# Linear attention, softmax attention and a batch-normalised sigmoid recurrence over tokens

A Trainium2 kernel in raw Bass, and a series of changes to it. Each change is traced through the code, then its result is given.

The batch is worked in `R` = 4 rounds, each holding four images of 256 tokens with their channels stacked on 128 partitions. TensorE does the products and transposes in eight PSUM banks that are reused by hand, ScalarE takes exponentials, sigmoids and PSUM copies, Vector takes reductions and normalisations, and GpSimd takes powers and part of the elementwise work. The recurrence runs as 64 chunks side by side, each with up to 12 warm-up steps and 4 kept steps, in two chains that alternate between TensorE and ScalarE. Neighbouring chunks are then compared, and a step-by-step loop recomputes the output if they disagree. Every order between engines, and on Vector, GpSimd and ScalarE also within the engine, comes from counted semaphores such as `s_wx`, `s_bnst` and `s_dve`; idle matmuls from `keep_awake` fill waits on TensorE.

## The inputs

The reference program's inputs, by name, type and shape:

~~~text
x: float32 [16, 16, 16, 32]
L0_conv_w_qkv: float32 [32, 384]
L0_conv_w_out: float32 [128, 32]
L0_conv_b_out: float32 [32]
L0_conv_g_ln: float32 [32]
L0_conv_b_ln: float32 [32]
L1_attn_Wq: float32 [32, 32]
L1_attn_Wk: float32 [32, 32]
L1_attn_Wv: float32 [32, 32]
L1_ffn_W: float32 [32, 32]
L1_ffn_V: float32 [32, 32]
L1_ffn_gamma: float32 [32]
L1_ffn_beta: float32 [32]
~~~

## The kernel

This version passes the check below. Parts that the changes do not touch are left out, as marked.

~~~python
from contextlib import ExitStack
import numpy as np
import concourse.bass as bass
from concourse import mybir
ALU = mybir.AluOpType
ACT = mybir.ActivationFunctionType
F32 = mybir.dt.float32
BF16 = mybir.dt.bfloat16
I32 = mybir.dt.int32
AX_X = mybir.AxisListType.X
P = 128
def conv_attn_rnn(nc, x, w_qkv, w_out, b_out, g_ln, b_ln, w_q, w_k, w_v, w_ffn, v_ffn, gamma, beta, out):
    B, HH, WW, C = x.shape
    T = HH * WW
    G = P // C
    R = B // G
    HALVES = T // P
    HEADS = w_out.shape[0] // C
    TW = HALVES * P
    TB = G * HALVES
    ATTN_SCALE = float(C) ** -0.5
    MASKED = -1e30
    EPS = 1e-5
    assert (P, G, R, HALVES, HEADS) == (128, 4, 4, 2, 4)
    STRIDE = 4
    CHUNKS = T // STRIDE
    WARM = 12
    LEAD = -(-WARM // STRIDE)
    STEPS = WARM + STRIDE
    CHAINS = 2
    RPC = R // CHAINS
    KEEP = {"inputs": 6, "input 1": 1, "input 2": 2, "value weights": 2,
            "queries 0": 2, "queries 1": 1, "keys 0": 2, "keys 1": 1,
            "projection 1": 3, "weights 0": 3, "turn 2": 3, "projection 2": 2,
            "second turns": 15, "second turn": 3, "batch statistics": 4, "scan": 9}
    AGREE = 2.0 ** -20
    with ExitStack() as ctx:
        def sb(name, shape, dt=F32):
            return ctx.enter_context(nc.sbuf_tensor(name, shape, dt))
        def sem(name):
            return ctx.enter_context(nc.semaphore(name))
        bank = [ctx.enter_context(nc.psum_tensor(f"bank{i}", [P, 512], F32)) for i in range(8)]
        x_tok = sb("x_tok", [P, HALVES, R, G, C])
        wqk4 = sb("wqk4", [P, 2 * P])
        wqk4_b = sb("wqk4_b", [P, 2 * P], BF16)
        wout_sb = sb("wout_sb", [P, C])
        wout_sum = sb("wout_sum", [P, 1])
        wout_c = sb("wout_c", [P, C])
        wout_bd = sb("wout_bd", [P, HEADS, C])
        wv_t = sb("wv_t", [P, C])
        proj = sb("proj", [C + 1, P + 1])
        brow = sb("brow", [C + 1, C])
# ... lines 53 to 64 left out
        table_in = sb("table_in", [P, 1])
        idle_b = sb("idle_b", [P, 512], BF16)
        ident = sb("ident", [P, P])
        ident_b = sb("ident_b", [P, P], BF16)
# ... lines 69 to 192 left out
        s_pv = sem("s_pv")
        s_pvT = sem("s_pvT")
        s_pvk = sem("s_pvk")
        s_attn = sem("s_attn")
        s_T2 = sem("s_T2")
        s_tn2T = sem("s_tn2T")
        s_wx = sem("s_wx")
        s_wxS = sem("s_wxS")
        s_bnst = sem("s_bnst")
        s_bnin = sem("s_bnin")
        s_bnsc = sem("s_bnsc")
        s_bnp = sem("s_bnp")
        s_bnve = sem("s_bnve")
        s_bnrs = sem("s_bnrs")
        s_wxn = sem("s_wxn")
        s_pre = [sem(f"s_pre{c}") for c in range(CHAINS)]
        s_y = [sem(f"s_y{c}") for c in range(CHAINS)]
        s_yT = sem("s_yT")
        s_fin = sem("s_fin")
        s_stored = sem("s_stored")
        s_worst = sem("s_worst")
        s_votes = sem("s_votes")
        s_flag = sem("s_flag")
        s_mm = sem("s_mm")
        s_state = sem("s_state")
        s_kept = sem("s_kept")
        def place(s):
            at = (s - WARM) // STRIDE
            return (s - WARM) % STRIDE, at, max(0, -at)
        def step_by_step(engine):
            engine.wait_ge(s_flag, 1)
            return engine.If(engine.value_load(again[0:1, 0:1], min_val=0, max_val=P) > 0)
# ... lines 225 to 227 left out
        vbank = [bank[7], bank[7], bank[7], bank[5]]
        wbank = [bank[4], bank[4], bank[4], bank[7]]
        def neg_banks(r):
            return (bank[7], bank[7]) if r == 0 else (bank[5], bank[5])
        block = ctx.enter_context(nc.Block())
        @block.sync
        def _(sp):
            def load(r):
                for h in range(HALVES):
                    sp.dma_start(x_tok[:, h, r],
                                 x.rearrange("b (h q) w c -> h (q w) b c", h=HALVES)[h, :, G * r:G * (r + 1)])\
                        .then_inc(s_x[r], 16)
            load(0)
            sp.dma_start(w_raw[:, 0:3 * P], w_qkv).then_inc(s_wraw, 16)
            load(1)
            load(2)
            sp.dma_start(wout_sb[:], w_out).then_inc(s_wout, 16)
            sp.dma_start(brow[C:C + 1, :], b_out.rearrange("(a c) -> a c", a=1)).then_inc(s_wout, 16)
            load(3)
            sp.dma_start(gln_bc[:], g_ln.partition_broadcast(P)).then_inc(s_lnp, 16)
            sp.dma_start(bln_bc[:], b_ln.partition_broadcast(P)).then_inc(s_lnp, 16)
            for n, w in enumerate((w_q, w_k, w_v, w_ffn, v_ffn)):
                sp.dma_start(w_raw[:, 3 * P + n * C:3 * P + (n + 1) * C], w).then_inc(s_wsmall, 16)
            for n, w in enumerate((gamma, beta)):
                at = 3 * P + 5 * C + n
                sp.dma_start(w_raw[:, at:at + 1], w.rearrange("(c a) -> c a", a=1)).then_inc(s_wsmall, 16)
            def store(time):
                for r in range(R):
                    sp.wait_ge(s_fin, time * R + r + 1)
                    sp.dma_start(out.rearrange("b (h q) w c -> (q w) (b h) c", h=HALVES)[:, TB * r:TB * (r + 1)],
                                 out_tok[:, r].rearrange("p g h c -> p (g h) c")).then_inc(s_stored, 16)
            store(0)
            with step_by_step(sp):
                store(1)
                sp.wait_ge(s_stored, 2 * 16 * R)
            sp.wait_ge(s_stored, 16 * R)
        @block.gpsimd
        def _(pool):
            count = [0]
            def link(ins):
                count[0] += 1
                ins.then_inc(s_pool, 1)
                pool.wait_ge(s_pool, count[0])
            def select(t, op, fill, base, pattern, mult=1):
                return pool.affine_select(out=t, in_=t, compare_op=op, fill=fill, base=base,
                                          pattern=pattern, channel_multiplier=mult)
# ... lines 274 to 279 left out
            def gn(r):
                pool.wait_ge(s_gnve, r + 1)
                pool.tensor_tensor(gn_rs[:, r:r + 1], gn_ve[:, r:r + 1], halfneg[:, 0:1], ALU.pow).then_inc(s_gnrs, 1)
            def gn_cast(r):
                pool.wait_ge(s_xnT, r + 1)
                pool.tensor_copy(xnT_b[:, r], xnT[:, r]).then_inc(s_xnTb, 1)
# ... lines 286 to 313 left out
            def heads(r):
                pool.wait_ge(s_z4, G * (r + 1))
                link(pool.tensor_tensor(z4[:, r, :, 0:2 * C], z4[:, r, :, 0:2 * C], z4[:, r, :, 2 * C:4 * C], ALU.add))
                pool.tensor_tensor(z[:, r], z4[:, r, :, 0:C], z4[:, r, :, C:2 * C], ALU.add).then_inc(s_z, 1)
                pool.wait_ge(s_z, r + 1)
                link(pool.tensor_tensor(zg[:, r], z[:, r], gln_bc[:, None, :].broadcast_to([P, 8, C]), ALU.mult))
            def power(n, r):
                pool.wait_ge(s_ve[n], r + 1)
                pool.tensor_tensor(ln_rs[:, n, r], ln_ve[:, n, r], halfneg[:], ALU.pow).then_inc(s_rs[n], 1)
                if n == 0:
                    pool.wait_ge(s_rs[0], r + 1)
                    link(pool.tensor_tensor(zg[:, r], zg[:, r],
                                            ln_rs[:, 0, r][:, :, None].broadcast_to([P, G * HALVES, C]), ALU.mult))
                    pool.tensor_tensor(t1[:, r], zg[:, r], xb[:, r], ALU.add).then_inc(s_t1, 1)
# ... lines 328 to 342 left out
            pool.wait_ge(s_bnve, 1)
            pool.tensor_tensor(bn_sc[:, 1:2], bn_sc[:, 0:1], halfneg[:, 0:1], ALU.pow).then_inc(s_bnrs, 1)
            pool.memset(state[:, :, 0:STRIDE - 1], 0.0).then_inc(s_kept, 1)
            with step_by_step(pool):
                with pool.Fori(0, CHUNKS) as j:
                    pool.wait_ge(s_state, (j + 1) * STRIDE + 1)
                    pool.tensor_copy(ys[:, :, bass.ds(j, 1), :], state[:, :, None, :]).then_inc(s_kept, 1)
        @block.scalar
        def _(act):
            def evac(dst, src, ready, n, done):
                act.wait_ge(ready, n)
                act.copy(dst, src).then_inc(done, 1)
            evac(wqk4[:], bank[0][:, 0:2 * P], s_rep, 1, s_wqk4)
            def xn1_out(r):
                evac(xn1[:, r, :, :, 0:C], xbank[r][:, 0:256].rearrange("p (h g c) -> p h g c", h=2, g=G),
                     s_xnk, r + 1, s_xn1)
            def exp_a(r):
                for g in range(G):
                    act.wait_ge(s_qk, r * G + g + 1)
                    act.activation(eqk[:, r, g], bank[g][:], ACT.Exp).then_inc(s_expA, 1)
            def square(n, src, r):
                act.wait_ge(s_sqin[n], r + 1)
                act.activation(sq[:, n % 2, r], src[:, r], ACT.Square).then_inc(s_sq[n], 1)
            def square_z(r):
                act.wait_ge(s_z, r + 1)
                act.activation(sq[:, 0, r], z[:, r], ACT.Square).then_inc(s_sq[0], 1)
            def gram_out(r):
                evac(gram[:, r], bank[4][0:C + 1, :], s_gram, r + 1, s_gramS)
            def turned(r):
                evac(tnT[:, r], tbank[r][:, 0:TW], s_T, r + 1, s_tnT)
                evac(tnT_b[:, r], tbank[r][:, 0:TW], s_T, r + 1, s_tnTb)
            def projected(r):
                evac(uT_b[:, r], bank[6][:, 0:TW], s_u, r + 1, s_uTb)
                evac(uT[:, r], bank[6][:, 0:TW], s_u, r + 1, s_uT)
                evac(v1[:, r, :, :, 0:C], bank[6][:, 256:512].rearrange("p (h g c) -> p h g c", h=2, g=G),
                     s_u, r + 1, s_v1)
            def values_out(r):
                evac(pvT[:, r], vbank[r][:].rearrange("p (b t) -> p b t", b=2), s_pv, 2 * (r + 1), s_pvT)
            def exp_b(r):
                for g in range(G):
                    act.wait_ge(s_st, r * G + g + 1)
                    act.activation(probsT[:, r, g], bank[g][:, 0:3 * P], ACT.Exp).then_inc(s_expB, 1)
            def turned_2(r):
                evac(tn2T[:, r], wbank[r][:, 0:TW], s_T2, r + 1, s_tn2T)
            def ffn_out(r):
                if r == R - 1:
                    act.wait_ge(s_bnst, R)
                evac(wxT[:, r], wbank[r][:, 0:TW], s_wx, r + 1, s_wxS)
            def deviation(r):
                act.wait_ge(s_ve[2], r + 1)
                act.activation(ln_sd[:, r], ln_ve[:, 2, r], ACT.Sqrt).then_inc(s_sd, 1)
            def square_1(r):
                square(1, tc[:, 0], r)
            def square_2(r):
                square(2, tc[:, 1], r)
# ... lines 398 to 434 left out
            values_out(2)
            act.activation(table_in[:], ones_f[:], ACT.Sqrt)
            values_out(3)
            turned_2(1)
# ... lines 439 to 441 left out
            square_2(3)
            deviation(3)
            turned_2(2)
            ffn_out(2)
            turned_2(3)
            ffn_out(3)
            act.activation(table_in[:], halfneg[:, 0:1], ACT.Sigmoid)
            for s in range(STEPS):
                m, at, j0 = place(s)
                for c in range(CHAINS):
                    rr = slice(c * RPC, (c + 1) * RPC)
                    dst = warm[:, s, rr, j0:] if s < WARM else ys[:, rr, :, s - WARM]
                    if s == 0:
                        if c == 0:
                            act.wait_ge(s_rows, 2)
                        act.wait_ge(s_bnsc, 1)
                        act.wait_ge(s_wxS, R)
                        act.activation(dst, wxT[:, rr].rearrange("p r (j m) -> p m r j", m=STRIDE)[:, m, :, 0:CHUNKS - j0],
                                       ACT.Sigmoid, bias=bn_sc[:, 6:7], scale=bn_sc[:, 4:5]).then_inc(s_y[c], 1)
                        continue
                    else:
                        act.wait_ge(s_pre[c], s)
                        src = bank[2 * c + s % 2][:, 0:RPC * CHUNKS].rearrange("p (r j) -> p r j", r=RPC)[:, :, j0:]
                    act.activation(dst, src, ACT.Sigmoid).then_inc(s_y[c], 1)
            with step_by_step(act):
                with act.Fori(0, CHUNKS) as j:
                    act.wait_ge(s_kept, j + 1)
                    for m in range(STRIDE):
                        act.wait_ge(s_mm, j * STRIDE + (m + 1))
                        act.activation(state[:, :, m], bank[m % 4][:, 0:R], ACT.Sigmoid).then_inc(s_state, 1)
        @block.vector
        def _(dve):
            count = [0]
            def link(ins):
                count[0] += 1
                ins.then_inc(s_dve, 1)
                dve.wait_ge(s_dve, count[0])
            dve.memset(idle_b[:], 1.0).then_inc(s_idle, 1)
            dve.memset(qshift[:], 0.0)
            dve.memset(kshift[:], 0.0)
# ... lines 482 to 489 left out
            def gn_stats_of(r):
                dve.wait_ge(s_xT, r + 1)
                link(dve.bn_stats(gn_stats[:, r], xbank[r][:, 0:TW]))
                link(dve.bn_aggr(gn_mv[:, r], gn_stats[:, r]))
                dve.tensor_scalar(gn_ve[:, r:r + 1], gn_mv[:, r, 1:2], EPS, None, ALU.add).then_inc(s_gnve, 1)
            def gn_apply(r):
                dve.wait_ge(s_gnrs, r + 1)
                dve.tensor_scalar(xnT[:, r], xbank[r][:, 0:TW], gn_mv[:, r, 0:1], gn_rs[:, r:r + 1],
                                  ALU.subtract, ALU.mult).then_inc(s_xnT, 1)
# ... lines 499 to 513 left out
            def weights_2():
                dve.wait_ge(s_wpe, 1)
                dve.tensor_copy(wv_t[:], bank[7][:, 0:C]).then_inc(s_wev, 1)
            def weights_3():
                dve.wait_ge(s_wpe, 2)
                dve.tensor_copy(proj[0:C, 0:P], bank[7][0:C, 0:P]).then_inc(s_wev, 1)
            def weights_4():
                dve.wait_ge(s_small4, 1)
                dve.tensor_tensor(small_bd[:], small4[:, 0:5 * C].rearrange("p (n c) -> p n c", n=5)[:, :, None, :]
                                  .broadcast_to([P, 5, G, C]), blockmask[:, None].broadcast_to([P, 5, G, C]),
                                  ALU.mult).then_inc(s_wprep, 1)
# ... lines 525 to 533 left out
            def max_a(r):
                for g in range(G):
                    dve.wait_ge(s_maxA, r * G + g + 1)
                    dve.tensor_reduce(qmax_b[:, r, :, g, :],
                                      bank[g][:, 0:256].rearrange("p (h e d) -> p h e d", h=2, d=C), AX_X, ALU.max)
                    dve.tensor_reduce(kmax_b[:, r, g:g + 1], bank[g][:, 256:512], AX_X, ALU.max).then_inc(s_redA, 1)
            def shift_a(r):
                dve.wait_ge(s_negA, r + 1)
                dve.tensor_copy(qshift[0:32, r], neg_banks(r)[0][0:32, 384:])
                dve.tensor_copy(kshift[0:G, r], neg_banks(r)[1][0:G, 256:384]).then_inc(s_shA, 1)
# ... lines 544 to 555 left out
            def heads(r, gs):
                for g in gs:
# ... lines 558 to 561 left out
                    dve.tensor_tensor(z4[:, r].rearrange("p (h g) (e c) -> p g h e c", h=2, e=HEADS)[:, g],
                                      o[:, :, 0:P].rearrange("p h (e c) -> p h e c", e=HEADS),
                                      rq[:, :, :, None].broadcast_to([P, 2, HEADS, C]), ALU.mult).then_inc(s_z4, 1)
            def bc(t):
                return t[:, :, None].broadcast_to([P, G * HALVES, C])
            def variance(n, r):
                dve.wait_ge(s_sq[n], r + 1)
                link(dve.tensor_reduce(ln_sum[:, n, r], sq[:, n % 2, r], AX_X, ALU.add))
                dve.tensor_scalar(ln_ve[:, n, r], ln_sum[:, n, r], 1.0 / C, EPS, ALU.mult, ALU.add).then_inc(s_ve[n], 1)
            def center(n, src, r):
                link(dve.tensor_reduce(ln_mean[:, n, r], src[:, r], AX_X, ALU.add))
                link(dve.tensor_scalar(ln_mean[:, n, r], ln_mean[:, n, r], 1.0 / C, None, ALU.mult))
                dve.tensor_tensor(tc[:, n - 1, r], src[:, r], bc(ln_mean[:, n, r]), ALU.subtract).then_inc(s_sqin[n], 1)
            def normalize(n, r):
                if n == 2 and r >= 2:
                    dve.wait_ge(s_sd, r - 1)
                    link(dve.reciprocal(ln_rs[:, n, r], ln_sd[:, r]))
                else:
                    dve.wait_ge(s_rs[n], r + 1)
                dve.tensor_tensor(tn[:, n - 1, r].rearrange("p h g c -> p (h g) c"), tc[:, n - 1, r],
                                  bc(ln_rs[:, n, r]), ALU.mult).then_inc(s_tn[n - 1], 1)
            def gain(r):
                dve.wait_ge(s_t1, r + 1)
                center(1, t1, r)
            def max_b(r):
                for g in range(G):
                    dve.wait_ge(s_maxB, r * G + g + 1)
                    dve.tensor_reduce(smax_b[:, r, 0, g:g + 1], bank[g][:, 0:P], AX_X, ALU.max)
                    dve.tensor_reduce(smax_b[:, r, 1, g:g + 1], bank[g][:, P:3 * P], AX_X, ALU.max).then_inc(s_redB, 1)
            def shift_b(r):
                dve.wait_ge(s_negB, r + 1)
                dve.tensor_copy(sshift[0:8, r], bank[5][0:8, 0:P]).then_inc(s_shB, 1)
            def attend(r):
                dve.wait_ge(s_pvk, r + 1)
                pv = vbank[r][:].rearrange("p (k n) -> p k n", n=2 * C)
                link(dve.reciprocal(psum_r[:, r], pv[:, :, C]))
                dve.tensor_tensor(attn[:, r], pv[:, :, 0:C], bc(psum_r[:, r]), ALU.mult).then_inc(s_attn, 1)
            def add_attention(r):
                dve.wait_ge(s_attn, r + 1)
                link(dve.tensor_tensor(t2[:, r], attn[:, r], t1[:, r], ALU.add))
                center(2, t2, r)
            def wx_stats(r):
                dve.wait_ge(s_wx if r == R - 1 else s_wxS, r + 1)
                dve.bn_stats(bn_stats[:, r], wbank[r][:, 0:TW] if r == R - 1 else wxT[:, r]).then_inc(s_bnst, 1)
            gn_stats_of(0)
            dve.wait_ge(s_wqk4, 1)
            dve.tensor_copy(wqk4_b[:], wqk4[:]).then_inc(s_wqkb, 1)
            gn_apply(0)
            dve.wait_ge(s_xnT, 1)
            dve.tensor_copy(xnT_b[:, 0], xnT[:, 0]).then_inc(s_xnTb, 1)
            gn_stats_of(1)
            gn_apply(1)
            gn_stats_of(2)
            max_a(0)
            weights_2()
            gn_apply(2)
            shift_a(0)
            gn_stats_of(3)
            weights_1()
# ... lines 621 to 677 left out
            add_attention(1)
            wx_stats(0)
            variance(2, 1)
            normalize(2, 1)
            attend(2)
            add_attention(2)
            attend(3)
            variance(2, 2)
            add_attention(3)
            normalize(2, 2)
            variance(2, 3)
            wx_stats(1)
            normalize(2, 3)
            wx_stats(2)
            wx_stats(3)
            dve.wait_ge(s_bnst, R)
            link(dve.bn_aggr(bn_mv[:], bn_stats[:].rearrange("p r n -> p (r n)")))
            dve.scalar_tensor_tensor(out=bn_mv[:, 1:2], in0=bn_mv[:, 0:1], scalar=bn_mv[:, 0:1], in1=bn_mv[:, 1:2],
                                     op0=ALU.mult, op1=ALU.add).then_inc(s_bnin, 1)
            dve.wait_ge(s_bnp, 1)
            dve.tensor_scalar(bn_sc[:, 2:3], bank[6][:, 0:1], -1.0, None, ALU.mult)
            link(dve.tensor_scalar(bn_sc[:, 3:4], bank[6][:, 1:2], EPS, None, ALU.add))
            dve.scalar_tensor_tensor(out=bn_sc[:, 0:1], in0=bank[6][:, 0:1], scalar=bn_sc[:, 2:3],
                                     in1=bn_sc[:, 3:4], op0=ALU.mult, op1=ALU.add).then_inc(s_bnve, 1)
            dve.wait_ge(s_bnrs, 1)
            link(dve.tensor_tensor(bn_sc[:, 4:5], bn_sc[:, 1:2], gam4, ALU.mult))
            dve.scalar_tensor_tensor(out=bn_sc[:, 6:7], in0=bn_sc[:, 4:5], scalar=bn_sc[:, 2:3], in1=bet4,
                                     op0=ALU.mult, op1=ALU.add).then_inc(s_bnsc, 1)
            dve.wait_ge(s_bnsc, 1)
            dve.wait_ge(s_wxS, R)
            for s in range(1, STRIDE + 1):
                m = place(s)[0]
                dve.tensor_scalar(wxn[:, m], wxT[:].rearrange("p r (j m) -> p m r j", m=STRIDE)[:, m],
                                  bn_sc[:, 4:5], bn_sc[:, 6:7], ALU.mult, ALU.add).then_inc(s_wxn, 1)
            def residual(time):
                for r in range(R):
                    dve.wait_ge(s_yT, time * R + r + 1)
                    dve.tensor_tensor(
                        out_tok[:, r].rearrange("p g h c -> p h g c"),
                        bank[4 + r][:, 0:TW].rearrange("p (h g c) -> p h g c", h=HALVES, g=G),
                        t2[:, r].rearrange("p (h g) c -> p h g c", h=HALVES), ALU.add).then_inc(s_fin, 1)
            dve.memset(state[:, :, STRIDE - 1:], 0.0).then_inc(s_state, 1)
            residual(0)
            link(dve.tensor_tensor(diff[:], warm[:, WARM - 1, :, 1:], ys[:, :, 0:CHUNKS - 1, STRIDE - 1], ALU.subtract))
            link(dve.tensor_tensor(diff[:], diff[:], diff[:], ALU.mult))
            link(dve.tensor_reduce(worst[:, 0:1], diff[:].rearrange("p r j -> p (r j)"), AX_X, ALU.max))
            dve.tensor_scalar(worst[:, 1:2], worst[:, 0:1], AGREE ** 2, None, ALU.is_gt).then_inc(s_worst, 1)
            dve.wait_ge(s_votes, 1)
            dve.tensor_copy(again[:], bank[0][0:1, 0:1]).then_inc(s_flag, 1)
            with step_by_step(dve):
                dve.wait_ge(s_stored, 16 * R)
                residual(1)
        @block.tensor
        def _(pe):
            def rows(t, g):
                return t[C * g:C * (g + 1)]
            def keep_awake(place_of_wait, at=7):
                for _ in range(KEEP[place_of_wait]):
                    pe.matmul(bank[at][:], idle_b[:, 0:P], idle_b[:], start=True, stop=True)
            rep = rep_id[:].rearrange("p g c -> p (g c)")
            def x_in(r):
                pe.wait_ge(s_x[r], 16 * HALVES)
                if r == 3:
                    pe.wait_ge(s_xn1, 2)
                for h in range(HALVES):
                    ins = pe.transpose(xbank[r][:, h * P:(h + 1) * P], x_tok[:, h, r].rearrange("p g c -> p (g c)"),
                                       ident[:])
                ins.then_inc(s_xT, 1)
            def x_back(r):
                pe.wait_ge(s_xnT, r + 1)
                for h in range(HALVES):
                    ins = pe.transpose(xbank[r][:, h * P:(h + 1) * P], xnT[:, r, h * P:(h + 1) * P], ident[:])
                ins.then_inc(s_xnk, 1)
            def value_weights():
                pe.transpose(bank[7][:, 0:C], w_raw[:, 2 * P:3 * P], ident[0:C, 0:C]).then_inc(s_wpe, 1)
            def projection():
                pe.wait_ge(s_wev, 1)
                pe.wait_ge(s_wprep, 1)
                pe.matmul(bank[7][0:C, 0:P], wv_t[:], wout_bd[:].rearrange("p h c -> p (h c)"),
                          start=True, stop=True).then_inc(s_wpe, 1)
            def small_rows():
                pe.wait_ge(s_wsmall, 16 * 7)
                pe.wait_ge(s_wev, 2)
                pe.matmul(bank[7][:, 0:5 * C + 2], rep, w_raw[:, 3 * P:], start=True, stop=True).then_inc(s_rep, 1)
            def small_blocks():
                pe.wait_ge(s_wprep, 2)
                bd = [small_bd[:, n].rearrange("p g c -> p (g c)") for n in range(5)]
                pe.matmul(bank[7][:, 0:P], bd[0], bd[1], start=True, stop=True)
                for n in range(3):
                    ins = pe.transpose(bank[7][:, (n + 1) * P:(n + 2) * P], bd[2 + n], ident[:])
                ins.then_inc(s_wpe, 1)
            def max_a(r):
                if r == 0:
                    pe.wait_ge(s_wqkb, 1)
                pe.wait_ge(s_xnTb, r + 1)
                for h in range(HALVES):
                    for g in range(G):
                        if r and h == 0:
                            pe.wait_ge(s_expA, (r - 1) * G + g + 1)
                        pe.matmul(bank[g][:, h * P:(h + 1) * P], rows(xnT_b, g)[:, r, h * P:(h + 1) * P],
                                  rows(wqk4_b, g)[:, 0:P], start=True, stop=True)
                for g in range(G):
                    pe.matmul(bank[g][:, 256:512], rows(wqk4_b, g)[:, P:2 * P], rows(xnT_b, g)[:, r, :],
                              start=True, stop=True).then_inc(s_maxA, 1)
            def neg_a(r):
                if r == 0:
                    pe.wait_ge(s_wev, 1)
                if r == 1:
                    pe.wait_ge(s_xn1, R)
                pe.wait_ge(s_redA, G * (r + 1))
                pe.matmul(neg_banks(r)[0][0:32, 384:], qmax_b[:, r].rearrange("p h g e -> p (h g e)"), negid_b[:],
                          start=True, stop=True)
                pe.matmul(neg_banks(r)[1][0:G, 256:384], kmax_b[:, r], negid_b[:], start=True, stop=True).then_inc(s_negA, 1)
            def queries(r):
                for g in range(G):
                    if r == 0 and g % 2 == 0:
                        pe.wait_ge(s_xn1, 1)
                        keep_awake("queries 0", at=4)
                    if r == 1 and g % 2 == 0:
                        pe.wait_ge(s_xn1, 3)
                        keep_awake("queries 1", at=6)
                    pe.wait_ge(s_redA, r * G + g + 1)
                    pe.matmul(bank[g][:, 0:256], rows(wqk4, g)[:, 0:P], rows(xnT, g)[:, r, :],
                              start=True, stop=True)
            def keys(r, h):
                if r + h <= 1:
                    keep_awake(f"keys {r}", at=(4, 6)[r])
                for g in range(G):
                    pe.matmul(bank[g][:, 256 + h * P:256 + (h + 1) * P], rows(xnT, g)[:, r, h * P:(h + 1) * P],
                              rows(wqk4, g)[:, P:2 * P], start=False, stop=True, skip_group_check=True)
            def shifts_a(r):
                pe.wait_ge(s_shA, r + 1)
                if r == 0:
                    pe.wait_ge(s_const, 1)
                for g in range(G):
                    for h in range(HALVES):
                        pe.matmul(bank[g][:, h * P:(h + 1) * P], sel32[:, h * G + g, :], qshift[:, r],
                                  start=False, stop=True, skip_group_check=True)
                    for h in range(HALVES):
                        ins = pe.matmul(bank[g][:, 256 + h * P:256 + (h + 1) * P], sel4[:, g, :], kshift[:, r],
                                        start=False, stop=True, skip_group_check=True)
                    ins.then_inc(s_qk, 1)
            def grams(r):
                if r == 0:
                    pe.wait_ge(s_xn1, 1)
                if r == R - 1:
                    pe.wait_ge(s_z4, G * r)
                elif r >= 2:
                    pe.wait_ge(s_z4, G * (r - 1))
                for g in range(G):
                    pe.wait_ge(s_expA, r * G + g + 1)
# ... lines 829 to 841 left out
            def outs(r, gs):
                if r == 0 and gs and gs[0] == 0:
                    pe.wait_ge(s_wev, 3)
                for g in gs:
                    pe.wait_ge(s_ctxS, 2 * r + g // 2 + 1)
                    if r * G + g >= 2:
                        pe.wait_ge(s_z4, r * G + g - 1)
                    if g == 1 and r + 2 < R:
                        pe.wait_ge(s_gramS, r + 2)
# ... lines 851 to 853 left out
                    ins.then_inc(s_out, 1)
            def turn(r):
                if r == 0:
                    pe.wait_ge(s_z4, 2 * G)
                elif r == 1:
                    pe.wait_ge(s_ctxS, 2 * R)
                if r:
                    pe.wait_ge(s_tnTb, r)
                    pe.wait_ge(s_shB, r)
                pe.wait_ge(s_tn[0], r + 1)
                for h in range(HALVES):
                    ins = pe.transpose(tbank[r][:, h * P:(h + 1) * P], tn[:, 0, r, h].rearrange("p g c -> p (g c)"),
                                       ident[:])
                ins.then_inc(s_T, 1)
            def project(r):
                if r:
                    pe.wait_ge(s_v1, r)
                else:
                    pe.wait_ge(s_ctxS, 6)
                pe.wait_ge(s_tnT, r + 1)
                pe.matmul(bank[6][:, 0:TW], score_bd[:], tnT[:, r], start=True, stop=True)
                for h in range(HALVES):
                    ins = pe.matmul(bank[6][:, 256 + h * P:256 + (h + 1) * P], tnT[:, r, h * P:(h + 1) * P],
                                    wvT_bd[:], start=True, stop=True)
                ins.then_inc(s_u, 1)
# ... lines 879 to 897 left out
            def neg_b(r):
                pe.wait_ge(s_redB, G * (r + 1))
                if r:
                    pe.wait_ge(s_tnTb, r + 1)
                pe.matmul(bank[5][0:8, 0:P], smax_b[:, r].rearrange("p h g -> p (h g)"), negid_b[:],
                          start=True, stop=True).then_inc(s_negB, 1)
            def scores(r, ks):
                if ks == 0:
                    pe.wait_ge(s_uT, r + 1)
                for g in range(G):
                    pe.wait_ge(s_redB, r * G + g + 1)
                    pe.matmul(bank[g][:, 256 * ks:256 * ks + TW - ks * P], rows(tnT, g)[:, r, ks * P:(ks + 1) * P],
                              rows(uT, g)[:, r, ks * P:TW], start=(ks == 0), stop=True,
                              skip_group_check=(ks == 1))
            def masks(r):
                for g in range(G):
                    for ks in range(HALVES):
                        pe.matmul(bank[g][:, 256 * ks:256 * ks + P], ident_b[:], mask_st[:],
                                  start=False, stop=True, skip_group_check=True)
# ... lines 917 to 925 left out
            def values(r, b):
                if r == 0:
                    pe.wait_ge(s_z4, G * R)
                elif r < 3:
                    pe.wait_ge(s_attn, r)
                else:
                    pe.wait_ge(s_shB, R)
                pe.wait_ge(s_v1, r + 1)
                for g in (2 * b, 2 * b + 1):
                    pe.wait_ge(s_expB, r * G + g + 1)
                    for ks in range(HALVES):
                        ins = pe.matmul(vbank[r][64 * (g % 2):64 * (g % 2) + 64, b * TW + ks * P:(b + 1) * TW],
                                        v1[:, r, ks, g, :], probsT[:, r, g, 256 * ks:TW + ks * P],
                                        start=(ks == 0), stop=(ks == 1))
                ins.then_inc(s_pv, 1)
            def values_back(r):
                pe.wait_ge(s_pvT, r + 1)
                for h in range(HALVES):
                    for b in range(2):
                        ins = pe.transpose(vbank[r][:, (2 * h + b) * P:(2 * h + b + 1) * P],
                                           pvT[:, r, b, h * P:(h + 1) * P], ident[:])
                ins.then_inc(s_pvk, 1)
            def turn_2(r):
                pe.wait_ge(s_tn[1], r + 1)
                if r == 3:
                    pe.wait_ge(s_attn, 3)
                elif r:
                    pe.wait_ge(s_wxS, r)
                for h in range(HALVES):
                    ins = pe.transpose(wbank[r][:, h * P:(h + 1) * P], tn[:, 1, r, h].rearrange("p g c -> p (g c)"),
                                       ident[:])
                ins.then_inc(s_T2, 1)
            def ffn(r):
                pe.wait_ge(s_tn2T, r + 1)
                pe.matmul(wbank[r][:, 0:TW], wT_bd[:], tn2T[:, r], start=True, stop=True).then_inc(s_wx, 1)
            pe.wait_ge(s_idle, 1)
            keep_awake("inputs")
            pe.wait_ge(s_ident, 2)
            x_in(0)
            pe.wait_ge(s_wraw, 16)
            pe.matmul(bank[0][:, 0:2 * P], rep, w_raw[:, 0:2 * P], start=True, stop=True).then_inc(s_rep, 1)
            x_in(1)
            keep_awake("input 1")
            x_in(2)
            keep_awake("input 2")
            x_back(0)
            pe.wait_ge(s_wqk4, 1)
            max_a(0)
            x_back(1)
            keep_awake("value weights")
            value_weights()
            queries(0)
            neg_a(0)
            x_back(2)
            keys(0, 0)
            x_in(3)
            keys(0, 1)
            shifts_a(0)
            projection()
            for r in range(R):
                if r >= 1:
                    contexts(r - 1)
                if r + 1 < R:
                    max_a(r + 1)
                    if r == 0:
                        x_back(3)
                        small_rows()
                    grams(r)
                    outs(r - 1, (0,) if r else ())
                    queries(r + 1)
                    neg_a(r + 1)
                    outs(r - 1, (1,) if r else ())
                    keys(r + 1, 0)
                    outs(r - 1, (2,) if r else ())
                    if r == 0:
                        small_blocks()
                    keys(r + 1, 1)
                    outs(r - 1, (3,) if r else ())
                    shifts_a(r + 1)
                else:
                    turn(0)
                    outs(r - 1, (0,))
                    pe.wait_ge(s_tnTb, 1)
# ... lines 1009 to 1015 left out
            scores(0, 1)
            pe.wait_ge(s_v1, 1)
            pe.wait_ge(s_shB, 1)
            contexts(3)
            masks(0)
            shifts_b(0)
            outs(3, (0, 1))
            for r in range(R):
                if r == 0:
                    turn(1)
                    outs(3, (2, 3))
                else:
                    values(r - 1, 0)
                if r == 0:
                    pe.wait_ge(s_v1, 1)
                    keep_awake("projection 1", at=6)
                if r == 1:
                    keep_awake("projection 2", at=4)
                if r + 1 < R:
                    project(r + 1)
                if r == 0:
                    pe.wait_ge(s_expB, G)
                    keep_awake("weights 0", at=3)
                if r >= 1:
                    values(r - 1, 1)
                if r + 1 < R:
                    max_b(r + 1)
                if r == 2:
                    turn_2(0)
                if r == 3:
                    values(3, 0)
                if r >= 1:
                    values_back(r - 1)
                if r == 2:
                    ffn(0)
                if r + 1 < R:
                    scores(r + 1, 0)
                    neg_b(r + 1)
                    scores(r + 1, 1)
                    if r == 0:
                        pe.wait_ge(s_z4, G * R)
                        keep_awake("turn 2", at=7)
                    if r + 2 < R:
                        turn(r + 2)
                    masks(r + 1)
                    shifts_b(r + 1)
            values(3, 1)
            turn_2(1)
            values_back(3)
            ffn(1)
            keep_awake("second turns", at=3)
            for r in range(2, R):
                turn_2(r)
                keep_awake("second turn", at=3)
                ffn(r)
            keep_awake("batch statistics", at=3)
            pe.wait_ge(s_bnin, 1)
            pe.matmul(bank[6][:, 0:2], groupavg[:].rearrange("p g c -> p (g c)"), bn_mv[:],
                      start=True, stop=True).then_inc(s_bnp, 1)
            keep_awake("scan", at=3)
            def part(c, s):
                return bank[2 * c + s % 2][:, 0:RPC * CHUNKS].rearrange("p (r j) -> p r j", r=RPC)
            def inputs(c, s):
                m, at, j0 = place(s)
                if s >= 3:
                    pe.wait_ge(s_y[c], s - 1)
                if s <= STRIDE:
                    pe.wait_ge(s_wxn, s)
                pe.matmul(part(c, s)[:, :, j0:], ident[:], wxn[:, m, c * RPC:(c + 1) * RPC, j0 + at:CHUNKS + at],
                          start=True, stop=False)
            for c in range(CHAINS):
                inputs(c, 1)
            for s in range(1, STEPS):
                j0 = place(s)[2]
                for c in range(CHAINS):
                    rr = slice(c * RPC, (c + 1) * RPC)
                    src = warm[:, s - 1, rr, j0:] if s <= WARM else ys[:, rr, :, s - 1 - WARM]
                    pe.wait_ge(s_y[c], s)
                    pe.matmul(part(c, s)[:, :, j0:], vT_bd[:], src, start=False, stop=True).then_inc(s_pre[c], 1)
                    if s + 1 < STEPS:
                        inputs(c, s + 1)
            def back(time):
                for r in range(R):
                    if time:
                        pe.wait_ge(s_fin, R)
                    else:
                        pe.wait_ge(s_y[r // RPC], STEPS)
                    for h in range(HALVES):
                        js = slice(h * CHUNKS // 2, (h + 1) * CHUNKS // 2)
# ... lines 1105 to 1108 left out
            pe.wait_ge(s_worst, 1)
            pe.matmul(bank[0][0:1, 0:1], worst[:, 1:2], ones_f[:], start=True, stop=True).then_inc(s_votes, 1)
            with step_by_step(pe):
                with pe.Fori(0, CHUNKS) as j:
                    for m in range(STRIDE):
                        pe.matmul(bank[m % 4][:, 0:R], ident[:], wxn[:, m, :, bass.ds(j, 1)], start=True, stop=False)
                        pe.wait_ge(s_state, j * STRIDE + (m + 1))
                        pe.matmul(bank[m % 4][:, 0:R], vT_bd[:], state[:, :, (m + STRIDE - 1) % STRIDE],
                                  start=False, stop=True).then_inc(s_mm, 1)
                pe.wait_ge(s_kept, CHUNKS + 1)
                back(1)
_INS = ["x", "L0_conv_w_qkv", "L0_conv_w_out", "L0_conv_b_out", "L0_conv_g_ln", "L0_conv_b_ln", "L1_attn_Wq",
        "L1_attn_Wk", "L1_attn_Wv", "L1_ffn_W", "L1_ffn_V", "L1_ffn_gamma", "L1_ffn_beta"]
def kernel(**inputs):
# ... lines 1123 to 1126 left out
    for name in _INS:
        a = np.ascontiguousarray(inputs[name])
        arrays[f"in_{name}_dram"] = a
        args.append(nc.dram_tensor(f"in_{name}_dram", a.shape, mybir.dt.from_np(a.dtype), kind="ExternalInput").ap())
    shape = np.asarray(inputs["x"]).shape
    args.append(nc.dram_tensor("out_0_dram", shape, F32, kind="ExternalOutput").ap())
# ... lines 1133 to 1136 left out
~~~

## The check

Each version is built for the chip and then run in the instruction-level simulator with its race detector on. The run must end, and the outputs must be finite and agree with the reference within bounds. A version can fail by a data race (a PSUM bank conflict among them), a semaphore race, a deadlock, NaN or inf, wrong values, a read of memory that it has not written, or a refusal by the build. The simulator fills memory that was never written with NaN and refuses most reads of bytes that still belong to an earlier tile.

## Change 1, to the kernel above

~~~diff
--- before.py
+++ after.py
@@ -29,11 +29,11 @@
     STEPS = WARM + STRIDE
     CHAINS = 2
     RPC = R // CHAINS
-    KEEP = {"inputs": 6, "input 1": 1, "input 2": 2, "value weights": 2,
-            "queries 0": 2, "queries 1": 1, "keys 0": 2, "keys 1": 1,
-            "projection 1": 3, "weights 0": 3, "turn 2": 3, "projection 2": 2,
-            "second turns": 15, "second turn": 3, "batch statistics": 4, "scan": 9}
     AGREE = 2.0 ** -20
+    EARLY = (6, 2, 2, 1)
+    KA = (2, 1, 2, 1)
+    MID = (3, 3)
+    TAIL = (15, 3, 0, 8, 11)
     with ExitStack() as ctx:
         def sb(name, shape, dt=F32):
             return ctx.enter_context(nc.sbuf_tensor(name, shape, dt))
@@ -205,6 +205,7 @@
         s_bnve = sem("s_bnve")
         s_bnrs = sem("s_bnrs")
         s_wxn = sem("s_wxn")
+        s_zero = sem("s_zero")
         s_pre = [sem(f"s_pre{c}") for c in range(CHAINS)]
         s_y = [sem(f"s_y{c}") for c in range(CHAINS)]
         s_yT = sem("s_yT")
@@ -601,8 +602,8 @@
                 link(dve.tensor_tensor(t2[:, r], attn[:, r], t1[:, r], ALU.add))
                 center(2, t2, r)
             def wx_stats(r):
-                dve.wait_ge(s_wx if r == R - 1 else s_wxS, r + 1)
-                dve.bn_stats(bn_stats[:, r], wbank[r][:, 0:TW] if r == R - 1 else wxT[:, r]).then_inc(s_bnst, 1)
+                dve.wait_ge(s_wx, r + 1)
+                dve.bn_stats(bn_stats[:, r], wbank[r][:, 0:TW]).then_inc(s_bnst, 1)
             gn_stats_of(0)
             dve.wait_ge(s_wqk4, 1)
             dve.tensor_copy(wqk4_b[:], wqk4[:]).then_inc(s_wqkb, 1)
@@ -731,9 +732,10 @@
         def _(pe):
             def rows(t, g):
                 return t[C * g:C * (g + 1)]
-            def keep_awake(place_of_wait, at=7):
-                for _ in range(KEEP[place_of_wait]):
-                    pe.matmul(bank[at][:], idle_b[:, 0:P], idle_b[:], start=True, stop=True)
+            def keep_awake(n, blocks=4, at=7):
+                for _ in range(n):
+                    pe.matmul(bank[at][:, 0:blocks * P], idle_b[:, 0:P], idle_b[:, 0:blocks * P],
+                              start=True, stop=True)
             rep = rep_id[:].rearrange("p g c -> p (g c)")
             def x_in(r):
                 pe.wait_ge(s_x[r], 16 * HALVES)
@@ -792,16 +794,16 @@
                 for g in range(G):
                     if r == 0 and g % 2 == 0:
                         pe.wait_ge(s_xn1, 1)
-                        keep_awake("queries 0", at=4)
+                        keep_awake(KA[0], at=4)
                     if r == 1 and g % 2 == 0:
                         pe.wait_ge(s_xn1, 3)
-                        keep_awake("queries 1", at=6)
+                        keep_awake(KA[1], at=6)
                     pe.wait_ge(s_redA, r * G + g + 1)
                     pe.matmul(bank[g][:, 0:256], rows(wqk4, g)[:, 0:P], rows(xnT, g)[:, r, :],
                               start=True, stop=True)
             def keys(r, h):
                 if r + h <= 1:
-                    keep_awake(f"keys {r}", at=(4, 6)[r])
+                    keep_awake(KA[2 + r], at=(4, 6)[r])
                 for g in range(G):
                     pe.matmul(bank[g][:, 256 + h * P:256 + (h + 1) * P], rows(xnT, g)[:, r, h * P:(h + 1) * P],
                               rows(wqk4, g)[:, P:2 * P], start=False, stop=True, skip_group_check=True)
@@ -959,20 +961,20 @@
                 pe.wait_ge(s_tn2T, r + 1)
                 pe.matmul(wbank[r][:, 0:TW], wT_bd[:], tn2T[:, r], start=True, stop=True).then_inc(s_wx, 1)
             pe.wait_ge(s_idle, 1)
-            keep_awake("inputs")
+            keep_awake(EARLY[0])
             pe.wait_ge(s_ident, 2)
             x_in(0)
             pe.wait_ge(s_wraw, 16)
             pe.matmul(bank[0][:, 0:2 * P], rep, w_raw[:, 0:2 * P], start=True, stop=True).then_inc(s_rep, 1)
             x_in(1)
-            keep_awake("input 1")
+            keep_awake(EARLY[3])
             x_in(2)
-            keep_awake("input 2")
+            keep_awake(EARLY[1])
             x_back(0)
             pe.wait_ge(s_wqk4, 1)
             max_a(0)
             x_back(1)
-            keep_awake("value weights")
+            keep_awake(EARLY[2])
             value_weights()
             queries(0)
             neg_a(0)
@@ -1028,14 +1030,12 @@
                     values(r - 1, 0)
                 if r == 0:
                     pe.wait_ge(s_v1, 1)
-                    keep_awake("projection 1", at=6)
-                if r == 1:
-                    keep_awake("projection 2", at=4)
+                    keep_awake(MID[0], at=6)
                 if r + 1 < R:
                     project(r + 1)
                 if r == 0:
                     pe.wait_ge(s_expB, G)
-                    keep_awake("weights 0", at=3)
+                    keep_awake(MID[1], at=3)
                 if r >= 1:
                     values(r - 1, 1)
                 if r + 1 < R:
@@ -1052,9 +1052,6 @@
                     scores(r + 1, 0)
                     neg_b(r + 1)
                     scores(r + 1, 1)
-                    if r == 0:
-                        pe.wait_ge(s_z4, G * R)
-                        keep_awake("turn 2", at=7)
                     if r + 2 < R:
                         turn(r + 2)
                     masks(r + 1)
@@ -1063,16 +1060,16 @@
             turn_2(1)
             values_back(3)
             ffn(1)
-            keep_awake("second turns", at=3)
+            keep_awake(TAIL[0], at=3)
             for r in range(2, R):
                 turn_2(r)
-                keep_awake("second turn", at=3)
+                keep_awake(TAIL[1], at=3)
                 ffn(r)
-            keep_awake("batch statistics", at=3)
+                keep_awake(TAIL[2 + r - 2], at=3)
             pe.wait_ge(s_bnin, 1)
             pe.matmul(bank[6][:, 0:2], groupavg[:].rearrange("p g c -> p (g c)"), bn_mv[:],
                       start=True, stop=True).then_inc(s_bnp, 1)
-            keep_awake("scan", at=3)
+            keep_awake(TAIL[4], at=3)
             def part(c, s):
                 return bank[2 * c + s % 2][:, 0:RPC * CHUNKS].rearrange("p (r j) -> p r j", r=RPC)
             def inputs(c, s):
~~~

The idle matmul counts move from `KEEP` into tuples, the `s_z4` wait and idle matmuls before `turn(2)` go, and `wx_stats` now reads `wbank[r]` after `s_wx` for every r. Two things are to be checked: whether `ffn_out` and `wx_stats` are ordered in their reads of each `wbank[r]`, and whether `turn_2(r + 1)` writes bank 4 only after `bn_stats` has finished reading it.

`wbank[r]` is `bank[4]` for r = 0 to 2 and `bank[7]` for r = 3. `ffn(r)` raises `s_wx` to r + 1, and `ffn_out(r)` then reads the bank on ScalarE; only r = 3 also waits for `s_bnst` at `R`. `wx_stats(r)` now reads the same columns on Vector after `dve.wait_ge(s_wx, r + 1)`. When `s_wx` reaches 1, both reads of bank 4 are released on all 128 partitions, and neither waits for the other. The Trainium skill's page "PSUM — Partial Sum Buffer" forbids two engines on one bank and quadrant at once, reads included.

`turn_2(1)` and `turn_2(2)` write bank 4 after `s_wxS` at 1 and 2, which counts ScalarE copies only. `turn_2(1)` also needs `normalize(2, 1)`, queued behind `wx_stats(0)`. `turn_2(2)` needs `normalize(2, 2)`, queued ahead of `wx_stats(1)`, so its write has no order after that read.

That second fault lies later. The collision of the two reads for r = 0 on bank 4 is met first.

Verdict: it fails with a data race.

Result: the version failed with a data race.

~~~text
PsumBankConflict: PSUM bank conflict (core 0): DVE READ(bank4) and the earlier Activation READ(bank4) both use PSUM bank 4, partitions 0-31, and nothing orders them: the earlier instruction is Activation instruction #71 and engine DVE is only synchronized with Activation instructions through #70. Two engines may not access one 2048-byte PSUM bank within the same 32-partition quadrant at the same time, reads included and whether or not their bytes overlap (here partitions 0-127 on Activation and 0-127 on DVE): the bank is one single-ported RAM per partition and the hardware does not arbitrate. On trn2 the NEFF runs to completion and NRT reports TRAINIUM_NC_ERROR_TYPE_PSUM_COLLISION (NRT_EXEC_COMPLETED_WITH_ERR, code 1004), a colliding read can return corrupted data and a colliding Activation or DVE write is mostly dropped; measured for every pairing of a PE write, an Activation read or write and a DVE read or write in one block, clean across quadrants and across banks. Order the two with a semaphore wait, or put them on different banks. (neuron-cc's scheduler fences such pairs, in a pass concourse does not run; Tile serializes the accesses to each PSUM bank.)
[cut]
~~~

## Change 2, to the kernel above

~~~diff
--- before.py
+++ after.py
@@ -29,11 +29,11 @@
     STEPS = WARM + STRIDE
     CHAINS = 2
     RPC = R // CHAINS
-    KEEP = {"inputs": 6, "input 1": 1, "input 2": 2, "value weights": 2,
-            "queries 0": 2, "queries 1": 1, "keys 0": 2, "keys 1": 1,
-            "projection 1": 3, "weights 0": 3, "turn 2": 3, "projection 2": 2,
-            "second turns": 15, "second turn": 3, "batch statistics": 4, "scan": 9}
     AGREE = 2.0 ** -20
+    EARLY = (6, 2, 2, 1)
+    KA = (2, 1, 2, 1)
+    MID = (3, 3)
+    TAIL = (15, 3, 0, 8, 11)
     with ExitStack() as ctx:
         def sb(name, shape, dt=F32):
             return ctx.enter_context(nc.sbuf_tensor(name, shape, dt))
@@ -205,6 +205,7 @@
         s_bnve = sem("s_bnve")
         s_bnrs = sem("s_bnrs")
         s_wxn = sem("s_wxn")
+        s_zero = sem("s_zero")
         s_pre = [sem(f"s_pre{c}") for c in range(CHAINS)]
         s_y = [sem(f"s_y{c}") for c in range(CHAINS)]
         s_yT = sem("s_yT")
@@ -454,11 +455,8 @@
                     if s == 0:
                         if c == 0:
                             act.wait_ge(s_rows, 2)
-                        act.wait_ge(s_bnsc, 1)
-                        act.wait_ge(s_wxS, R)
-                        act.activation(dst, wxT[:, rr].rearrange("p r (j m) -> p m r j", m=STRIDE)[:, m, :, 0:CHUNKS - j0],
-                                       ACT.Sigmoid, bias=bn_sc[:, 6:7], scale=bn_sc[:, 4:5]).then_inc(s_y[c], 1)
-                        continue
+                        act.wait_ge(s_wxn, 1)
+                        src = wxn[:, m, rr, 0:CHUNKS - j0]
                     else:
                         act.wait_ge(s_pre[c], s)
                         src = bank[2 * c + s % 2][:, 0:RPC * CHUNKS].rearrange("p (r j) -> p r j", r=RPC)[:, :, j0:]
@@ -731,9 +729,10 @@
         def _(pe):
             def rows(t, g):
                 return t[C * g:C * (g + 1)]
-            def keep_awake(place_of_wait, at=7):
-                for _ in range(KEEP[place_of_wait]):
-                    pe.matmul(bank[at][:], idle_b[:, 0:P], idle_b[:], start=True, stop=True)
+            def keep_awake(n, blocks=4, at=7):
+                for _ in range(n):
+                    pe.matmul(bank[at][:, 0:blocks * P], idle_b[:, 0:P], idle_b[:, 0:blocks * P],
+                              start=True, stop=True)
             rep = rep_id[:].rearrange("p g c -> p (g c)")
             def x_in(r):
                 pe.wait_ge(s_x[r], 16 * HALVES)
@@ -792,16 +791,16 @@
                 for g in range(G):
                     if r == 0 and g % 2 == 0:
                         pe.wait_ge(s_xn1, 1)
-                        keep_awake("queries 0", at=4)
+                        keep_awake(KA[0], at=4)
                     if r == 1 and g % 2 == 0:
                         pe.wait_ge(s_xn1, 3)
-                        keep_awake("queries 1", at=6)
+                        keep_awake(KA[1], at=6)
                     pe.wait_ge(s_redA, r * G + g + 1)
                     pe.matmul(bank[g][:, 0:256], rows(wqk4, g)[:, 0:P], rows(xnT, g)[:, r, :],
                               start=True, stop=True)
             def keys(r, h):
                 if r + h <= 1:
-                    keep_awake(f"keys {r}", at=(4, 6)[r])
+                    keep_awake(KA[2 + r], at=(4, 6)[r])
                 for g in range(G):
                     pe.matmul(bank[g][:, 256 + h * P:256 + (h + 1) * P], rows(xnT, g)[:, r, h * P:(h + 1) * P],
                               rows(wqk4, g)[:, P:2 * P], start=False, stop=True, skip_group_check=True)
@@ -959,20 +958,20 @@
                 pe.wait_ge(s_tn2T, r + 1)
                 pe.matmul(wbank[r][:, 0:TW], wT_bd[:], tn2T[:, r], start=True, stop=True).then_inc(s_wx, 1)
             pe.wait_ge(s_idle, 1)
-            keep_awake("inputs")
+            keep_awake(EARLY[0])
             pe.wait_ge(s_ident, 2)
             x_in(0)
             pe.wait_ge(s_wraw, 16)
             pe.matmul(bank[0][:, 0:2 * P], rep, w_raw[:, 0:2 * P], start=True, stop=True).then_inc(s_rep, 1)
             x_in(1)
-            keep_awake("input 1")
+            keep_awake(EARLY[3])
             x_in(2)
-            keep_awake("input 2")
+            keep_awake(EARLY[1])
             x_back(0)
             pe.wait_ge(s_wqk4, 1)
             max_a(0)
             x_back(1)
-            keep_awake("value weights")
+            keep_awake(EARLY[2])
             value_weights()
             queries(0)
             neg_a(0)
@@ -1028,14 +1027,12 @@
                     values(r - 1, 0)
                 if r == 0:
                     pe.wait_ge(s_v1, 1)
-                    keep_awake("projection 1", at=6)
-                if r == 1:
-                    keep_awake("projection 2", at=4)
+                    keep_awake(MID[0], at=6)
                 if r + 1 < R:
                     project(r + 1)
                 if r == 0:
                     pe.wait_ge(s_expB, G)
-                    keep_awake("weights 0", at=3)
+                    keep_awake(MID[1], at=3)
                 if r >= 1:
                     values(r - 1, 1)
                 if r + 1 < R:
@@ -1052,9 +1049,6 @@
                     scores(r + 1, 0)
                     neg_b(r + 1)
                     scores(r + 1, 1)
-                    if r == 0:
-                        pe.wait_ge(s_z4, G * R)
-                        keep_awake("turn 2", at=7)
                     if r + 2 < R:
                         turn(r + 2)
                     masks(r + 1)
@@ -1063,16 +1057,16 @@
             turn_2(1)
             values_back(3)
             ffn(1)
-            keep_awake("second turns", at=3)
+            keep_awake(TAIL[0], at=3)
             for r in range(2, R):
                 turn_2(r)
-                keep_awake("second turn", at=3)
+                keep_awake(TAIL[1], at=3)
                 ffn(r)
-            keep_awake("batch statistics", at=3)
+                keep_awake(TAIL[2 + r - 2], at=3)
             pe.wait_ge(s_bnin, 1)
             pe.matmul(bank[6][:, 0:2], groupavg[:].rearrange("p g c -> p (g c)"), bn_mv[:],
                       start=True, stop=True).then_inc(s_bnp, 1)
-            keep_awake("scan", at=3)
+            keep_awake(TAIL[4], at=3)
             def part(c, s):
                 return bank[2 * c + s % 2][:, 0:RPC * CHUNKS].rearrange("p (r j) -> p r j", r=RPC)
             def inputs(c, s):
~~~

The idle matmul counts move into tuples, the `s_z4` wait before `turn(2)` goes, and the scan's first sigmoid now reads `wxn` after `s_wxn` reaches 1 instead of scaling `wxT` itself. Two things are to be checked: whether `wxn[:, m, rr, 0:CHUNKS - j0]` holds the inputs belonging to `warm[:, 0, rr, j0:]`, and whether `s_wxn` at 1 means that slice `m = place(0)[0]` is written.

`place(0)` gives m = (0 - 12) % 4 = 0, at = -3 and j0 = 3, and `CHUNKS` is 64, so the new source is `wxn[:, 0, rr, 0:61]`. `inputs` takes step s from columns `j0 + at:CHUNKS + at` of slice m, which for step 0 are also 0 to 61. The target `warm[:, 0, rr, 3:]` has 61 columns. The slice is the right one for step 0, once it is written.

The printed writer of `wxn` is the Vector loop `for s in range(1, STRIDE + 1)`, with one slice and one increment of `s_wxn` per trip. `place(1)` to `place(4)` give m = 1, 2, 3 and then 0. So `s_wxn` at 1 says only that `wxn[:, 1]` is written, and slice 0 is complete at 4.

ScalarE is released by `act.wait_ge(s_wxn, 1)` after the first trip, while slices 2 and 3 still stand ahead of slice 0 on Vector's in-order queue. The sigmoid for s = 0 reads `wxn[:, 0]` before anything has been put there.

Verdict: it reads memory that it has not written, or goes out of bounds.

Result: the version read memory that it had not written, or went out of bounds.

~~~text
RuntimeError: Attempt to read data for sbuf tensor wxn (id: 85) accessed memory that's uninitialized
~~~

## Change 3, to the kernel above

~~~diff
--- before.py
+++ after.py
@@ -29,11 +29,11 @@
     STEPS = WARM + STRIDE
     CHAINS = 2
     RPC = R // CHAINS
-    KEEP = {"inputs": 6, "input 1": 1, "input 2": 2, "value weights": 2,
-            "queries 0": 2, "queries 1": 1, "keys 0": 2, "keys 1": 1,
-            "projection 1": 3, "weights 0": 3, "turn 2": 3, "projection 2": 2,
-            "second turns": 15, "second turn": 3, "batch statistics": 4, "scan": 9}
     AGREE = 2.0 ** -20
+    EARLY = (6, 2, 2, 1)
+    KA = (2, 1, 2, 1)
+    MID = (3, 3)
+    TAIL = (15, 3, 0, 8, 11)
     with ExitStack() as ctx:
         def sb(name, shape, dt=F32):
             return ctx.enter_context(nc.sbuf_tensor(name, shape, dt))
@@ -205,6 +205,7 @@
         s_bnve = sem("s_bnve")
         s_bnrs = sem("s_bnrs")
         s_wxn = sem("s_wxn")
+        s_zero = sem("s_zero")
         s_pre = [sem(f"s_pre{c}") for c in range(CHAINS)]
         s_y = [sem(f"s_y{c}") for c in range(CHAINS)]
         s_yT = sem("s_yT")
@@ -455,7 +456,6 @@
                         if c == 0:
                             act.wait_ge(s_rows, 2)
                         act.wait_ge(s_bnsc, 1)
-                        act.wait_ge(s_wxS, R)
                         act.activation(dst, wxT[:, rr].rearrange("p r (j m) -> p m r j", m=STRIDE)[:, m, :, 0:CHUNKS - j0],
                                        ACT.Sigmoid, bias=bn_sc[:, 6:7], scale=bn_sc[:, 4:5]).then_inc(s_y[c], 1)
                         continue
@@ -731,9 +731,10 @@
         def _(pe):
             def rows(t, g):
                 return t[C * g:C * (g + 1)]
-            def keep_awake(place_of_wait, at=7):
-                for _ in range(KEEP[place_of_wait]):
-                    pe.matmul(bank[at][:], idle_b[:, 0:P], idle_b[:], start=True, stop=True)
+            def keep_awake(n, blocks=4, at=7):
+                for _ in range(n):
+                    pe.matmul(bank[at][:, 0:blocks * P], idle_b[:, 0:P], idle_b[:, 0:blocks * P],
+                              start=True, stop=True)
             rep = rep_id[:].rearrange("p g c -> p (g c)")
             def x_in(r):
                 pe.wait_ge(s_x[r], 16 * HALVES)
@@ -792,16 +793,16 @@
                 for g in range(G):
                     if r == 0 and g % 2 == 0:
                         pe.wait_ge(s_xn1, 1)
-                        keep_awake("queries 0", at=4)
+                        keep_awake(KA[0], at=4)
                     if r == 1 and g % 2 == 0:
                         pe.wait_ge(s_xn1, 3)
-                        keep_awake("queries 1", at=6)
+                        keep_awake(KA[1], at=6)
                     pe.wait_ge(s_redA, r * G + g + 1)
                     pe.matmul(bank[g][:, 0:256], rows(wqk4, g)[:, 0:P], rows(xnT, g)[:, r, :],
                               start=True, stop=True)
             def keys(r, h):
                 if r + h <= 1:
-                    keep_awake(f"keys {r}", at=(4, 6)[r])
+                    keep_awake(KA[2 + r], at=(4, 6)[r])
                 for g in range(G):
                     pe.matmul(bank[g][:, 256 + h * P:256 + (h + 1) * P], rows(xnT, g)[:, r, h * P:(h + 1) * P],
                               rows(wqk4, g)[:, P:2 * P], start=False, stop=True, skip_group_check=True)
@@ -959,20 +960,20 @@
                 pe.wait_ge(s_tn2T, r + 1)
                 pe.matmul(wbank[r][:, 0:TW], wT_bd[:], tn2T[:, r], start=True, stop=True).then_inc(s_wx, 1)
             pe.wait_ge(s_idle, 1)
-            keep_awake("inputs")
+            keep_awake(EARLY[0])
             pe.wait_ge(s_ident, 2)
             x_in(0)
             pe.wait_ge(s_wraw, 16)
             pe.matmul(bank[0][:, 0:2 * P], rep, w_raw[:, 0:2 * P], start=True, stop=True).then_inc(s_rep, 1)
             x_in(1)
-            keep_awake("input 1")
+            keep_awake(EARLY[3])
             x_in(2)
-            keep_awake("input 2")
+            keep_awake(EARLY[1])
             x_back(0)
             pe.wait_ge(s_wqk4, 1)
             max_a(0)
             x_back(1)
-            keep_awake("value weights")
+            keep_awake(EARLY[2])
             value_weights()
             queries(0)
             neg_a(0)
@@ -1028,14 +1029,12 @@
                     values(r - 1, 0)
                 if r == 0:
                     pe.wait_ge(s_v1, 1)
-                    keep_awake("projection 1", at=6)
-                if r == 1:
-                    keep_awake("projection 2", at=4)
+                    keep_awake(MID[0], at=6)
                 if r + 1 < R:
                     project(r + 1)
                 if r == 0:
                     pe.wait_ge(s_expB, G)
-                    keep_awake("weights 0", at=3)
+                    keep_awake(MID[1], at=3)
                 if r >= 1:
                     values(r - 1, 1)
                 if r + 1 < R:
@@ -1052,9 +1051,6 @@
                     scores(r + 1, 0)
                     neg_b(r + 1)
                     scores(r + 1, 1)
-                    if r == 0:
-                        pe.wait_ge(s_z4, G * R)
-                        keep_awake("turn 2", at=7)
                     if r + 2 < R:
                         turn(r + 2)
                     masks(r + 1)
@@ -1063,16 +1059,16 @@
             turn_2(1)
             values_back(3)
             ffn(1)
-            keep_awake("second turns", at=3)
+            keep_awake(TAIL[0], at=3)
             for r in range(2, R):
                 turn_2(r)
-                keep_awake("second turn", at=3)
+                keep_awake(TAIL[1], at=3)
                 ffn(r)
-            keep_awake("batch statistics", at=3)
+                keep_awake(TAIL[2 + r - 2], at=3)
             pe.wait_ge(s_bnin, 1)
             pe.matmul(bank[6][:, 0:2], groupavg[:].rearrange("p g c -> p (g c)"), bn_mv[:],
                       start=True, stop=True).then_inc(s_bnp, 1)
-            keep_awake("scan", at=3)
+            keep_awake(TAIL[4], at=3)
             def part(c, s):
                 return bank[2 * c + s % 2][:, 0:RPC * CHUNKS].rearrange("p (r j) -> p r j", r=RPC)
             def inputs(c, s):
~~~

The idle matmul counts move into tuples, the `s_z4` wait before `turn(2)` goes, and the scan's first sigmoid no longer waits for `s_wxS` to reach `R`. Two things are to be checked: whether `s_bnsc` or another remaining wait guarantees that every `ffn_out` write to `wxT` has landed before that read, and whether the idle matmuls into `bank[3]` overwrite nothing still needed.

`s_bnsc` ends a chain that starts from four `bn_stats`. In it `wx_stats(0)` to `wx_stats(2)` wait for `s_wxS` at 1, 2 and 3, but `wx_stats(3)` waits for `s_wx` at 4 and reads `bank[7]` directly. `ffn_out(3)` waits for `s_bnst` at `R`, so its copy into `wxT[:, 3]` runs beside the chain, and its only signal is `s_wxS` at 4. The printed wait left for that count, `dve.wait_ge(s_wxS, R)`, comes after `s_bnsc` is raised. Chain 0 reads rounds 0 and 1, which are covered; chain 1 reads rounds 2 and 3, and round 3 is not.

The copy and the sigmoid share ScalarE's queue, with the `table_in` activation and chain 0's sigmoid between them. The Trainium skill's page "VectorE: DVE Perf Modes" notes that a same-engine read after write is treated as needing a semaphore, and none is left.

For `bank[3]`, `values(3, 1)` waits for `s_expB` at 16 ahead of the `TAIL` idle matmuls, and `inputs(1, 1)` restarts the bank after them, so they lose nothing there. Chain 1's first sigmoid reads `wxT[:, 3]` unordered.

Verdict: it fails with a data race.

Result: the version failed with a data race.

~~~text
RaceCondition: Single-core race (core 0)
READ(wxT) without proper synchronization with prior op WRITE(wxT) which is Activation instruction #89, but this READ is only synchronized with Activation instructions through #88.
Prior Instruction I-473 : ACT TensorCopy wait:S[s_wx]>=4 out=[dt.float32@wxT_set+768:[[1024, 128], [1, 256]]] in=[dt.float32@bank7_set:[[512, 128], [1, 256]]]  update:S[s_wxS]++1
Current Instruction I-479 : ACT Activation wait:S[s_bnsc]>=1 out=[dt.float32@warm_set+131:[[3072, 128], [64, 2], [1, 61]]] in=[dt.float32@wxT_set+512:[[1024, 128], [256, 2], [4, 61]], dt.float32@bn_sc_set+6:[[8, 128], [1, 1]], dt.float32@bn_sc_set+4:[[8, 128], [1, 1]], 0] func=ActivationFunctionType.Sigmoid  update:S[s_y1]++1
~~~

## Change 4, to the kernel above

~~~diff
--- before.py
+++ after.py
@@ -29,11 +29,11 @@
     STEPS = WARM + STRIDE
     CHAINS = 2
     RPC = R // CHAINS
-    KEEP = {"inputs": 6, "input 1": 1, "input 2": 2, "value weights": 2,
-            "queries 0": 2, "queries 1": 1, "keys 0": 2, "keys 1": 1,
-            "projection 1": 3, "weights 0": 3, "turn 2": 3, "projection 2": 2,
-            "second turns": 15, "second turn": 3, "batch statistics": 4, "scan": 9}
     AGREE = 2.0 ** -20
+    EARLY = (6, 2, 2, 1)
+    KA = (2, 1, 2, 1)
+    MID = (3, 3)
+    TAIL = (15, 3, 0, 8, 11)
     with ExitStack() as ctx:
         def sb(name, shape, dt=F32):
             return ctx.enter_context(nc.sbuf_tensor(name, shape, dt))
@@ -205,6 +205,7 @@
         s_bnve = sem("s_bnve")
         s_bnrs = sem("s_bnrs")
         s_wxn = sem("s_wxn")
+        s_zero = sem("s_zero")
         s_pre = [sem(f"s_pre{c}") for c in range(CHAINS)]
         s_y = [sem(f"s_y{c}") for c in range(CHAINS)]
         s_yT = sem("s_yT")
@@ -731,9 +732,10 @@
         def _(pe):
             def rows(t, g):
                 return t[C * g:C * (g + 1)]
-            def keep_awake(place_of_wait, at=7):
-                for _ in range(KEEP[place_of_wait]):
-                    pe.matmul(bank[at][:], idle_b[:, 0:P], idle_b[:], start=True, stop=True)
+            def keep_awake(n, blocks=4, at=7):
+                for _ in range(n):
+                    pe.matmul(bank[at][:, 0:blocks * P], idle_b[:, 0:P], idle_b[:, 0:blocks * P],
+                              start=True, stop=True)
             rep = rep_id[:].rearrange("p g c -> p (g c)")
             def x_in(r):
                 pe.wait_ge(s_x[r], 16 * HALVES)
@@ -792,16 +794,16 @@
                 for g in range(G):
                     if r == 0 and g % 2 == 0:
                         pe.wait_ge(s_xn1, 1)
-                        keep_awake("queries 0", at=4)
+                        keep_awake(KA[0], at=4)
                     if r == 1 and g % 2 == 0:
                         pe.wait_ge(s_xn1, 3)
-                        keep_awake("queries 1", at=6)
+                        keep_awake(KA[1], at=6)
                     pe.wait_ge(s_redA, r * G + g + 1)
                     pe.matmul(bank[g][:, 0:256], rows(wqk4, g)[:, 0:P], rows(xnT, g)[:, r, :],
                               start=True, stop=True)
             def keys(r, h):
                 if r + h <= 1:
-                    keep_awake(f"keys {r}", at=(4, 6)[r])
+                    keep_awake(KA[2 + r], at=(4, 6)[r])
                 for g in range(G):
                     pe.matmul(bank[g][:, 256 + h * P:256 + (h + 1) * P], rows(xnT, g)[:, r, h * P:(h + 1) * P],
                               rows(wqk4, g)[:, P:2 * P], start=False, stop=True, skip_group_check=True)
@@ -959,20 +961,20 @@
                 pe.wait_ge(s_tn2T, r + 1)
                 pe.matmul(wbank[r][:, 0:TW], wT_bd[:], tn2T[:, r], start=True, stop=True).then_inc(s_wx, 1)
             pe.wait_ge(s_idle, 1)
-            keep_awake("inputs")
+            keep_awake(EARLY[0])
             pe.wait_ge(s_ident, 2)
             x_in(0)
             pe.wait_ge(s_wraw, 16)
             pe.matmul(bank[0][:, 0:2 * P], rep, w_raw[:, 0:2 * P], start=True, stop=True).then_inc(s_rep, 1)
             x_in(1)
-            keep_awake("input 1")
+            keep_awake(EARLY[3])
             x_in(2)
-            keep_awake("input 2")
+            keep_awake(EARLY[1])
             x_back(0)
             pe.wait_ge(s_wqk4, 1)
             max_a(0)
             x_back(1)
-            keep_awake("value weights")
+            keep_awake(EARLY[2])
             value_weights()
             queries(0)
             neg_a(0)
@@ -1028,14 +1030,12 @@
                     values(r - 1, 0)
                 if r == 0:
                     pe.wait_ge(s_v1, 1)
-                    keep_awake("projection 1", at=6)
-                if r == 1:
-                    keep_awake("projection 2", at=4)
+                    keep_awake(MID[0], at=6)
                 if r + 1 < R:
                     project(r + 1)
                 if r == 0:
                     pe.wait_ge(s_expB, G)
-                    keep_awake("weights 0", at=3)
+                    keep_awake(MID[1], at=3)
                 if r >= 1:
                     values(r - 1, 1)
                 if r + 1 < R:
@@ -1052,9 +1052,6 @@
                     scores(r + 1, 0)
                     neg_b(r + 1)
                     scores(r + 1, 1)
-                    if r == 0:
-                        pe.wait_ge(s_z4, G * R)
-                        keep_awake("turn 2", at=7)
                     if r + 2 < R:
                         turn(r + 2)
                     masks(r + 1)
@@ -1063,16 +1060,16 @@
             turn_2(1)
             values_back(3)
             ffn(1)
-            keep_awake("second turns", at=3)
+            keep_awake(TAIL[0], at=3)
             for r in range(2, R):
                 turn_2(r)
-                keep_awake("second turn", at=3)
+                keep_awake(TAIL[1], at=3)
                 ffn(r)
-            keep_awake("batch statistics", at=3)
+                keep_awake(TAIL[2 + r - 2], at=3)
             pe.wait_ge(s_bnin, 1)
             pe.matmul(bank[6][:, 0:2], groupavg[:].rearrange("p g c -> p (g c)"), bn_mv[:],
                       start=True, stop=True).then_inc(s_bnp, 1)
-            keep_awake("scan", at=3)
+            keep_awake(TAIL[4], at=3)
             def part(c, s):
                 return bank[2 * c + s % 2][:, 0:RPC * CHUNKS].rearrange("p (r j) -> p r j", r=RPC)
             def inputs(c, s):
~~~

The idle matmul counts move from `KEEP` into tuples with some changed, and the idle matmuls before `project(2)` and, with their `s_z4` wait, before `turn(2)` are removed. Two things are to be checked: whether the remaining waits order `turn(2)` and `values(0, 0)` after all reads of the banks they write, and whether the idle matmuls into `bank[3]` after `ffn(3)` and before the scan overwrite nothing still needed.

`turn(2)` keeps its waits for `s_tnTb` at 2, `s_shB` at 2 and `s_tn[0]` at 3. Its bank is 5: `neg_b(2)` holds its write to `bank[5]` until `s_tnTb` is 3, while `values(0, 0)` writes `bank[7]` with no such wait. The printed reads of bank 5 since `turn(1)` are `turned(1)`, which ends at `s_tnTb` 2, and `shift_b(1)`, which gives `s_shB` 2. `masks(1)`, also released earlier, adds to banks that `scores(1, 1)` had already written. `values(0, 0)` carries its own `pe.wait_ge(s_z4, G * R)`, a count of 16.

The idle matmuls after `ffn(3)`, 8 of them, and before the scan, 11, write all of `bank[3]`. Ahead of them `values(3, 1)` waits for `s_expB` at 3 * 4 + 3 + 1 = 16, so `exp_b(3)` has finished with that bank. Its next use is `inputs(1, 1)`, in bank 2 * 1 + 1 = 3 with `start=True`. Matmuls complete in program order, and ScalarE then reads that bank only after `s_pre[1]`.

No printed line reads an idle result, so dropping those in banks 4 and 7 removes no data.

Verdict: it passes the check.

Result: the version passed the check.
